# Even spreading of the indirect scatter and gather DMAs over the pipeline slots, with every ninth transfer cut into four 32-row pieces

A Trainium2 kernel in raw Bass, reviewed for correctness before it was run.

## The reference

~~~python
import numpy as np
import jax
import jax.numpy as jnp
def _softmax(x, axis=-1):
    return jax.nn.softmax(x, axis=axis)
def _gelu(x):
    return jax.nn.gelu(x, approximate=True)
def _silu(x):
    return jax.nn.silu(x)
def _sigmoid(x):
    return jax.nn.sigmoid(x)
def _layernorm(x, axis=-1, eps=1e-05):
    m = jnp.mean(x, axis=axis, keepdims=True)
    v = jnp.var(x, axis=axis, keepdims=True)
    return (x - m) / jnp.sqrt(v + eps)
def _scatter_add(tgt, idx, src, axis=0):
    return tgt.at[idx].add(src)
def _segment_sum(src, seg, n):
    return jax.ops.segment_sum(src, seg, n)
kernel_name = 'mk_prb_d1_jaxref_r8_855086'
def setup_inputs(seed: int=0):
    np.random.seed(seed)
    _w = jnp.asarray
    def _L0_attn_setup():
        import jax, jax.numpy as jnp
        import numpy as np
        DIM = 128
        NUM_HEADS = 16
        key = jax.random.key(seed)
        k_x, k_qw, k_qb, k_pw, k_pb = jax.random.split(key, 5)
        x = jax.random.normal(k_x, (2, 256, DIM), dtype=jnp.float32)
        s = 1.0 / np.sqrt(DIM)
        qkv_w = jax.random.uniform(k_qw, (3 * DIM, DIM), minval=-s, maxval=s, dtype=jnp.float32)
        qkv_b = jax.random.uniform(k_qb, (3 * DIM,), minval=-s, maxval=s, dtype=jnp.float32)
        proj_w = jax.random.uniform(k_pw, (DIM, DIM), minval=-s, maxval=s, dtype=jnp.float32)
        proj_b = jax.random.uniform(k_pb, (DIM,), minval=-s, maxval=s, dtype=jnp.float32)
        return {'x': x, 'qkv_w': qkv_w, 'qkv_b': qkv_b, 'proj_w': proj_w, 'proj_b': proj_b}
    _L0_attn_in = _L0_attn_setup()
    def _L0_ffn_setup():
        import jax, jax.numpy as jnp
        import numpy as np
        B, T, D, H, E, TOPK = (2, 256, 128, 512, 8, 2)
        def sq_relu(x):
            return jnp.square(jax.nn.relu(x))
        key = jax.random.key(seed)
        ks = jax.random.split(key, 6)
        s = 0.02
        return {'x': jax.random.normal(ks[0], (B, T, D), dtype=jnp.float32), 'W_router': jax.random.normal(ks[1], (D, E), dtype=jnp.float32) * s, 'W_up': jax.random.normal(ks[2], (E, D, H), dtype=jnp.float32) * s, 'W_down': jax.random.normal(ks[3], (E, H, D), dtype=jnp.float32) * s, 'W_sh_up': jax.random.normal(ks[4], (D, H), dtype=jnp.float32) * s, 'W_sh_down': jax.random.normal(ks[5], (H, D), dtype=jnp.float32) * s}
    _L0_ffn_in = _L0_ffn_setup()
    _d = {'L0_attn_x': _L0_attn_in['x'], 'L0_attn_qkv_w': _L0_attn_in['qkv_w'], 'L0_attn_qkv_b': _L0_attn_in['qkv_b'], 'L0_attn_proj_w': _L0_attn_in['proj_w'], 'L0_attn_proj_b': _L0_attn_in['proj_b'], 'L0_ffn_W_router': _L0_ffn_in['W_router'], 'L0_ffn_W_up': _L0_ffn_in['W_up'], 'L0_ffn_W_down': _L0_ffn_in['W_down'], 'L0_ffn_W_sh_up': _L0_ffn_in['W_sh_up'], 'L0_ffn_W_sh_down': _L0_ffn_in['W_sh_down']}
    _x0 = _d['L0_attn_x']
    _d['L0_attn_x'] = jax.random.normal(jax.random.fold_in(jax.random.key(seed), 1), (16, 256, 128), dtype=_x0.dtype)
    del _x0
    return _d
def reference(L0_attn_x, L0_attn_qkv_w, L0_attn_qkv_b, L0_attn_proj_w, L0_attn_proj_b, L0_ffn_W_router, L0_ffn_W_up, L0_ffn_W_down, L0_ffn_W_sh_up, L0_ffn_W_sh_down):
    def _L0_attn_ref(x, qkv_w, qkv_b, proj_w, proj_b):
        import jax, jax.numpy as jnp
        import numpy as np
        DIM = 128
        NUM_HEADS = 16
        B, N, C = x.shape
        H = NUM_HEADS
        D = C // H
        qkv = x @ qkv_w.T + qkv_b
        qkv = qkv.reshape(B, N, 3, H, D)
        q, k, v = (qkv[:, :, i].transpose(0, 2, 1, 3) for i in range(3))
        scale = D ** (-0.5)
        attn = jnp.einsum('bhnd,bhmd->bhnm', q, k) * scale
        attn = jax.nn.softmax(attn, axis=-1)
        out = jnp.einsum('bhnm,bhmd->bhnd', attn, v)
        out = out.transpose(0, 2, 1, 3).reshape(B, N, C)
        return out @ proj_w.T + proj_b
    def _L0_ffn_ref(x, W_router, W_up, W_down, W_sh_up, W_sh_down):
        import jax, jax.numpy as jnp
        import numpy as np
        B, T, D, H, E, TOPK = (2, 256, 128, 512, 8, 2)
        def sq_relu(x):
            return jnp.square(jax.nn.relu(x))
        Bb, Tt, Dd = x.shape
        x_flat = x.reshape(-1, Dd)
        N = x_flat.shape[0]
        logits = x_flat @ W_router
        probs = jax.nn.sigmoid(logits)
        topk_probs, topk_idx = jax.lax.top_k(probs, TOPK)
        topk_probs = topk_probs / (jnp.sum(topk_probs, axis=-1, keepdims=True) + 1e-06)
        combine = jnp.zeros((N, E), dtype=x.dtype).at[jnp.arange(N)[:, None], topk_idx].add(topk_probs)
        out = sq_relu(x_flat @ W_sh_up) @ W_sh_down
        for e in range(E):
            h = sq_relu(x_flat @ W_up[e])
            out = out + combine[:, e:e + 1] * (h @ W_down[e])
        return out.reshape(Bb, Tt, Dd)
    x = L0_attn_x
    xn = _layernorm(x, axis=-1)
    x = x + _L0_attn_ref(xn, L0_attn_qkv_w, L0_attn_qkv_b, L0_attn_proj_w, L0_attn_proj_b) + _L0_ffn_ref(xn, L0_ffn_W_router, L0_ffn_W_up, L0_ffn_W_down, L0_ffn_W_sh_up, L0_ffn_W_sh_down)
    return x
_drawn_inputs = setup_inputs
def setup_inputs(seed=0):
    import zlib
    import numpy as np
    out = dict(_drawn_inputs(seed))
    spreads = {}
    factors = {'L0_ffn_W_router': 3.229, 'L0_ffn_W_up': 3.105, 'L0_ffn_W_down': 2.84}
    for name, (base, spread) in spreads.items():
        noise = np.random.default_rng([zlib.crc32(name.encode()), seed]).standard_normal(out[name].shape)
        drawn = base * np.exp(spread * noise) if base else spread * noise
        out[name] = jnp.asarray(drawn.astype(out[name].dtype))
    for name, factor in factors.items():
        out[name] = (out[name] * factor).astype(out[name].dtype)
    return out
~~~

## The kernel before

This version passed the check below.

Parts that the change does not touch are left out, as marked.

~~~python
from contextlib import ExitStack
import concourse.bass as bass
from concourse import mybir
F32 = mybir.dt.float32
F32R = mybir.dt.float32r
I32 = mybir.dt.int32
ALU = mybir.AluOpType
ACT = mybir.ActivationFunctionType
AX_X = mybir.AxisListType.X
P = 128
B, T, D = 16, 256, 128
NH, HD = 16, 8
QUADS, LANES = 4, 4
TT = T // P
TILES = B * TT
E, H = 8, 512
HC = H // P
FFNS = E + 1
SCALE = HD ** -0.5
EPS = 1e-5
SLOTS = 8
VW = 32
ONE = 2 * HD
CHUNK = 4
CHUNKS = TILES // CHUNK
POOLED = 3
PARTS = 3
TOP = 31
BANDS = 3
PAIRS = TILES + E - 1
NT = 2 * PAIRS
LATE = FFNS - 4
ROUTED_AT = 8
TURN = {(-2, 3): 1, (-2, 5): 2, (-1, 0): 3, (-1, 2): 4, (-1, 4): 5, (-1, 6): 6, (-1, 7): 7}
ROUTE = {(-2, 2): 0, (-1, 1): 1, (-1, 3): 2, (-1, 4): 3, (-1, 5): 4, (-1, 7): 5, (0, 0): 6, (0, 1): 7}
CHOOSE = {(0, 3): (0, 1), (0, 4): (2,), (0, 5): (3,), (0, 6): (4,), (0, 7): (5,), (1, 0): (6,), (3, 0): (7,)}
PLACE = {(1, 2): 0, (1, 3): 1, (2, 2): 2, (3, 2): 3, (4, 2): 4}
FIRST = (1, 6)
SHARE = (2, 1, 1, 1, 1, 1, 1, 1)
EARLY = 1
GATHER = [(b, j) for b in range(ROUTED_AT + 1, B) for j in (0, 1, 2, 3, 3, 4, 5, 6, 7)]
FINAL = {divmod(max(b * SLOTS + j + 3, (c + 2) * SLOTS), SLOTS): c for c, (b, j) in enumerate(GATHER[3::4])}
RING = 3
WIDE = 256
FILL = {(-2, 3): 22, (-1, 0): 16}
def build(nc, x, wqkvT, bqkv, wprojT, bproj, w_router, w_up, w_down, w_sup, w_sdown, slots, results, out):
    with ExitStack() as ctx:
        def sb(name, shape, dt=F32):
            return ctx.enter_context(nc.sbuf_tensor(name, shape, dt))
        def bank(name, n=1):
            return ctx.enter_context(nc.psum_tensor(name, [P, 512 * n], F32))
        def sem(name):
            return ctx.enter_context(nc.semaphore(name))
        X = sb("X", [P, TILES, D])
        xT_hi = sb("xT_hi", [P, B * T], F32R)
        xT_lo = sb("xT_lo", [P, B * T], F32R)
        up_hi = sb("up_hi", [P, H], F32R)
# ... lines 58 to 69 left out
        ident = sb("ident", [P, P])
        bias = sb("bias", [P, 2])
        bias_rows = sb("bias_rows", [P, 2 * D])
        stats = sb("stats", [P, TILES, 6])
        mean_var = sb("mean_var", [P, TILES, 2])
        norms = sb("norms", [P, 4, TILES])
        chosen_rows = sb("chosen_rows", [P, 4, TILES])
        rank = sb("rank", [P, E])
        tile_counts = sb("tile_counts", [P, 6, E])
        tile_starts = sb("tile_starts", [P, TILES])
        block_index = sb("block_index", [1, PAIRS])
        block_expert = sb("block_expert", [1, PAIRS])
        block_up = sb("block_up", [1, PAIRS], I32)
        block_down = sb("block_down", [1, PAIRS], I32)
        place_of = sb("place_of", [P, 2, TILES], I32)
        pair_hi = sb("pair_hi", [P, 2, P], F32R)
        pair_lo = sb("pair_lo", [P, 2, P], F32R)
        gathered = sb("gathered", [P, RING, 2 * TT, D])
        resid = sb("resid", [P, 2, TT * D])
        early = sb("early", [P, EARLY, TT * D])
        later = sb("later", [P, 2, TILES * E])
        same = sb("same", [P, E])
        part_hi = sb("part_hi", [P, 2, 2, T], F32R)
        part_lo = sb("part_lo", [P, 2, 2, T], F32R)
        q_bands = sb("q_bands", [P, BANDS, QUADS, T], F32R)
        k_bands = sb("k_bands", [P, BANDS, QUADS, T], F32R)
        v_ones = sb("v_ones", [P, 2, TT, NH * VW])
        probs = sb("probs", [P, 4, 1024])
        maxes = sb("maxes", [P, 2, TT, LANES, 2])
        max_rows = sb("max_rows", [8, 2, T], F32R)
        out_raw = sb("out_raw", [P, 2, T])
# ... lines 101 to 105 left out
        rows = probs[0:1].rearrange("p a b -> p (a b)")
        sel = gathered[:, 0, 0:2, :]
        rawsh = out_raw[:].rearrange("p n t -> p (n t)")
        wst = gathered[:, 1].rearrange("p a d -> p (a d)")[:, 0:3 * D]
        xs = [a.rearrange("p (k d) -> p k d", d=D)[:, 2 * k:2 * k + 2]
              for a in (gathered[:, 1].rearrange("p a d -> p (a d)"), relu_T[:]) for k in range(2)]
        hr = probs[:, 0:2].rearrange("p r (c m) -> p r c m", c=HC)
        ys = gathered[:, 0]
        last_hidden = block_w[:].rearrange("p r (c m) -> p (r c) m", m=T)[:, 0:HC]
        tile_sums = gathered[:, 0, 2:4, :]
        counts = down_w[:, LATE:].rearrange("p e c d -> p (e c d)")[:, 6 * TILES * E:7 * TILES * E + E]
        def table(k):
            w = TILES * E
            return down_w[:, LATE:].rearrange("p e c d -> p (e c d)")[:, k * w:k * w + w].rearrange("p (t e) -> p t e", e=E)
        sbank = bank("sbank", 2)
        tbank = bank("tbank", 2)
# ... lines 122 to 155 left out
        logits_ready = sem("logits_ready")
        exp_logits_ready = sem("exp_logits_ready")
        dve_link = sem("dve_link")
        pool_link = sem("pool_link")
        expert_starts_ready = sem("expert_starts_ready")
        selectors_ready = sem("selectors_ready")
        same_ready = sem("same_ready")
        later_ready = sem("later_ready")
        tile_sums_done = sem("tile_sums_done")
        tile_sums_kept = sem("tile_sums_kept")
        counts_kept = sem("counts_kept")
        chosen_ready = sem("chosen_ready")
        counted = sem("counted")
        block_expert_ready = sem("block_expert_ready")
        places_ready = sem("places_ready")
        scattered = [sem("scattered0"), sem("scattered1")]
        pair_loaded = [sem(f"pair_loaded{c}") for c in range(4)]
        pair_turned = sem("pair_turned")
        pair_hi_ready = sem("pair_hi_ready")
        pair_lo_ready = sem("pair_lo_ready")
        block_up_done = sem("block_up_done")
        block_relu_ready = sem("block_relu_ready")
        block_squared = sem("block_squared")
        pair_down_done = sem("pair_down_done")
        result_ready = sem("result_ready")
        result_stored = [sem("result_stored0"), sem("result_stored1")]
        rows_gathered = [sem(f"rows_gathered{c}") for c in range(RING)]
        batch_final = sem("batch_final")
        first_expert_added = sem("first_expert_added")
        resid_loaded = [sem("resid_loaded0"), sem("resid_loaded1")]
        resid_biased = sem("resid_biased")
# ... lines 187 to 219 left out
        def has_end(b):
            return 1 <= b <= B
        def has_values(b):
            return 0 <= b < B
        def has_maxima(b):
            return -1 <= b < B - 1
        def has_projections(b):
            return b < B - 2
        ITERATIONS = range(-2, B + 1)
        def steps(step, eng):
# ... lines 230 to 237 left out
        def has(p):
            return not isinstance(p, int) or 0 <= p < PAIRS
        block = ctx.enter_context(nc.Block())
        @block.sync
        def _(sp):
# ... lines 243 to 246 left out
            tokens(0, 0, 4)
            for k, (dst, src) in enumerate(((wst[:], wqkvT), (rows[0:1, 0:384], bqkv), (rows[0:1, 384:512], bproj),
                                            (wrouter[:], w_router))):
                sp.dma_start(dst, src).then_inc(weights_loaded[k], 16)
# ... lines 251 to 255 left out
            sp.dma_start(down_w[:, 0], w_sdown.rearrange("(c p) d -> p c d", p=P)).then_inc(shared_down_loaded, 16)
            rows_of = wprojT.rearrange("(n g q d) c -> n q g d c", n=2, g=2, q=LANES)
            for n in range(2):
                for q in range(LANES):
                    for g in range(2):
                        to = 64 * n + 16 * q + HD * g
                        sp.dma_start(wproj[to:to + HD], rows_of[n, q, g]).then_inc(weights_loaded[4], 16)
            sp.wait_ge(bands_set, 2)
            def residual(b):
# ... lines 265 to 268 left out
            def bands(c):
                r = c % 2
                sp.wait_ge(qk_hi_ready, c + 1)
                if c == 1:
                    sp.wait_ge(slots_zeroed, 32)
                wait(sp, scores_T_done, (c - BANDS + 1) * SLOTS)
                place(c, q_bands, part_hi[:, r, 0, :], 0)
                place(c, q_bands, part_hi[:, r, 0, :], 2)
# ... lines 277 to 288 left out
            def body(b):
# ... lines 290 to 293 left out
                if has_maxima(b):
                    maxima(b + 1, 0)
                    if b != ROUTED_AT:
                        wait(sp, batch_added, b)
                        residual(b + 1)
                for j in range(SLOTS):
                    if (b, j) in FINAL:
                        store(FINAL[b, j])
            row = sp.alloc_register("expert_row")
            up_rows = w_up.rearrange("e p h -> (e p) h")
            def load_w(q, slot):
                sp.reg_load(row, block_up[0:1, bass.ds(q, 1)])
                sp.dma_start(block_w[:, slot, :], up_rows[bass.ds(sp.snap(row, min_val=0, max_val=(E - 1) * P), P), :]
                             ).then_inc(block_w_loaded[slot], 16)
            def routed():
                sp.wait_ge(scattered[0], 16 * TILES)
                sp.wait_ge(scattered[1], 16 * TILES)
                def load(q, slot):
                    rows_ = slots[bass.ds(q * 2 * P, 2 * P), :].rearrange("(k p) d -> p k d", p=P)
                    sp.dma_start(xs[slot], rows_).then_inc(pair_loaded[slot], 16)
                def load_next(q, slot):
                    sp.wait_ge(pair_turned, q + 1)
                    load(q + 4, slot)
                    sp.wait_ge(block_lo_ready, q + 1)
                    load_w(q + 4, slot)
                def store_result(q, r):
                    sp.wait_ge(result_ready, q + 1)
                    rows_ = results[bass.ds(q * 2 * P, 2 * P), :].rearrange("(k p) d -> p k d", p=P)
                    sp.dma_start(rows_, ys[:, 2 * r:2 * r + 2, :]).then_inc(result_stored[r], 16)
                for q in range(4):
                    if q == 2:
                        sp.wait_ge(batch_projected, ROUTED_AT)
                    load(q, q)
                sp.wait_ge(batch_added, ROUTED_AT)
                residual(ROUTED_AT + 1)
                for q in range(2):
                    load_next(q, q)
                rounds = (PAIRS - 8) // 4
                with sp.Fori(0, rounds) as i:
                    for c in range(2, 6):
                        load_next(i * 4 + c, c % 4)
                        store_result(i * 4 + (c - 2), c % 2)
                for q in range(2 + 4 * rounds, PAIRS - 4):
                    load_next(q, q % 4)
                    store_result(q - 2, q % 2)
                for q in range(PAIRS - 6, PAIRS):
                    store_result(q, q % 2)
            for b in ITERATIONS:
                body(b)
                if b in (1, 2, 4, 5):
                    if b == 4:
                        sp.wait_ge(places_ready, 2)
                    for e in {1: range(2), 2: range(2, 4), 4: range(4, 6), 5: range(6, 8)}[b]:
                        sp.dma_start(down_w[:, e + 1], w_down[e].rearrange("(c p) d -> p c d", p=P)).then_inc(down_loaded, 16)
                if b == 6:
                    for q in range(4):
                        load_w(q, q)
                if b == ROUTED_AT:
                    routed()
            for c in range(len(FINAL), B):
                store(c)
            sp.wait_ge(stored, 16 * B)
        @block.gpsimd
        def _(pool):
            nc.gpsimd.memset(ident[:], 0.0).then_inc(ident_ready, 1)
            pool.wait_ge(ident_ready, 1)
            nc.gpsimd.affine_select(out=ident[:], in_=ident[:], compare_op=ALU.not_equal, fill=1.0, base=0,
                                    pattern=[[-1, P]], channel_multiplier=1).then_inc(ident_ready, 1)
            nc.gpsimd.memset(k_bands[:].bitcast(F32), 1.0).then_inc(bands_set, 1)
            nc.gpsimd.memset(v_ones[:], 0.0).then_inc(v_ones_set, 1)
            pool.wait_ge(v_ones_set, 1)
            nc.gpsimd.memset(v_ones[:].rearrange("p r t (h c) -> p (r t h) c", c=VW)[:, :, ONE:ONE + 1], 1.0).then_inc(v_ones_set, 1)
            def selectors():
                nc.gpsimd.memset(sel, 1.0).then_inc(selectors_ready, 1)
                pool.wait_ge(selectors_ready, 1)
                nc.gpsimd.affine_select(out=sel[:, 0, :], in_=sel[:, 0, :], compare_op=ALU.is_gt, fill=0.0, base=0,
                                        pattern=[[1, P]], channel_multiplier=-1).then_inc(selectors_ready, 1)
                nc.gpsimd.iota(tile_starts[:], pattern=[[2 * P, TILES]], base=0, channel_multiplier=0,
                               allow_small_or_imprecise_dtypes=True).then_inc(selectors_ready, 1)
                nc.gpsimd.iota(block_index[:], pattern=[[1, PAIRS]], base=0, channel_multiplier=0,
                               allow_small_or_imprecise_dtypes=True).then_inc(selectors_ready, 1)
            def add_bias(b):
                pool.wait_ge(resid_loaded[b % 2], 16 * (b // 2 + 1))
                x2 = resid[:, b % 2, :].rearrange("p (t d) -> p t d", t=TT)
                nc.gpsimd.tensor_tensor(x2, x2, bias_rows[:, D:].unsqueeze(1).to_broadcast([P, TT, D]),
                                        ALU.add).then_inc(resid_biased, 1)
            def after_scores(b, j):
                pool.wait_ge(scores_T_done, b * SLOTS + j + 1)
            def dispatch(n):
                t, k = n // 2, n % 2
                r, c = t // TT % 2, t // TT // 2
                if n % (2 * TT) == 0 and c:
                    pool.wait_ge(scattered[r], 64 * c)
                pool.indirect_dma_start(
                    out=slots, out_offset=bass.IndirectOffsetOnAxis(ap=place_of[:, k, t:t + 1], axis=0),
                    in_=X[:, t, :], in_offset=None).then_inc(scattered[r], 16)
            def collect(n):
                c, k, t = n // 4, n // 2 % 2, n % 2
                if n % 4 == 0 and c >= RING:
                    pool.wait_ge(batch_final, c - RING + 1)
                pool.indirect_dma_start(
                    out=gathered[:, c % RING, k * TT + t, :], out_offset=None, in_=results,
                    in_offset=bass.IndirectOffsetOnAxis(ap=place_of[:, k, c * TT + t:c * TT + t + 1], axis=0),
                ).then_inc(rows_gathered[c % RING], 16)
            def split(src):
                nc.gpsimd.tensor_copy(up_hi[:], src).then_inc(up_hi_ready, 1)
                pool.wait_ge(up_hi_ready, 1)
                nc.gpsimd.tensor_tensor(up_lo[:], src, up_hi[:].bitcast(F32), ALU.subtract).then_inc(up_lo_ready, 1)
            selectors()
            pool.wait_ge(same_ready, 1)
            for h in range(2):
                nc.gpsimd.tensor_copy(later[:, h, 0:TILES * E].rearrange("p (t e) -> p t e", e=E),
                                      same[:].unsqueeze(1).to_broadcast([P, TILES, E])).then_inc(later_ready, 1)
                pool.wait_ge(later_ready, 2 * h + 1)
                nc.gpsimd.affine_select(out=later[:, h, 0:TILES * E], in_=later[:, h, 0:TILES * E], compare_op=ALU.is_gt, fill=0.0,
                                        base=-P * h, pattern=[[1, TILES * E]], channel_multiplier=-1).then_inc(later_ready, 1)
            pool.wait_ge(shared_up_loaded, 16)
            split(rawsh)
            pool.wait_ge(rstd_ready, 3)
            for c in range(CHUNKS - POOLED, CHUNKS):
                for t in range(CHUNK * c, CHUNK * c + CHUNK):
# ... lines 415 to 418 left out
            def link(ins):
                links[0] += 1
                ins.then_inc(pool_link, 1)
                pool.wait_ge(pool_link, links[0])
            def place():
                spot, work, halves, spots = table(0), table(3), table(4), chosen_rows[:, 2, :].unsqueeze(2)
                pool.wait_ge(expert_starts_ready, 1)
                link(nc.gpsimd.tensor_tensor(spot, table(6), tile_counts[:, 4, :].unsqueeze(1).to_broadcast([P, TILES, E]), ALU.add))
                for k in range(2):
                    link(nc.gpsimd.tensor_tensor(work, spot, table(1 + k), ALU.mult))
                    link(nc.gpsimd.tensor_tensor(halves[:, :, 0:4], work[:, :, 0:4], work[:, :, 4:8], ALU.add))
                    link(nc.gpsimd.tensor_tensor(halves[:, :, 4:6], halves[:, :, 0:2], halves[:, :, 2:4], ALU.add))
                    link(nc.gpsimd.tensor_tensor(spots, halves[:, :, 4:5], halves[:, :, 5:6], ALU.add))
                    nc.gpsimd.tensor_copy(place_of[:, k, :], chosen_rows[:, 2, :]).then_inc(places_ready, 1)
                    pool.wait_ge(places_ready, k + 1)
            pool.wait_ge(bias_ready, 1)
            sent, fetched = 0, 0
            for b in range(B):
                if b < 2:
                    add_bias(b)
                if b == FIRST[0]:
                    place()
                    pool.wait_ge(slots_zeroed, 32)
                if b == ROUTED_AT + 1:
                    for r in range(2):
                        pool.wait_ge(result_stored[r], 16 * ((PAIRS + 1 - r) // 2))
                for j in range(SLOTS):
                    if b > 1 and j == 3:
                        add_bias(b)
                    for k in range(SHARE[j]):
                        if FIRST <= (b, j) < (ROUTED_AT + 1, 0) and sent < 2 * TILES:
                            if k == 0:
                                after_scores(b, j)
                            dispatch(sent)
                            sent += 1
                    if b > ROUTED_AT:
                        after_scores(b, j)
                        for _ in range(GATHER.count((b, j))):
                            collect(fetched)
                            fetched += 1
            for n in range(fetched, 4 * B):
                collect(n)
        @block.scalar
        def _(act):
            def high_part(c):
                act.wait_ge(chunk_turned, c + 1)
                nc.scalar.activation(xT_hi[:, 512 * c:512 * c + 512], t_half[c % 2], ACT.Copy).then_inc(xT_hi_ready, 1)
            def roots(k, t0, t1):
                act.wait_ge(variances_ready, k)
                nc.scalar.activation(norms[:, 1, t0:t1], norms[:, 0, t0:t1], ACT.Sqrt).then_inc(roots_ready, 1)
            def standardise(c):
                for t in range(CHUNK * c, CHUNK * c + CHUNK):
                    ins = nc.scalar.activation(X[:, t, :], X[:, t, :], ACT.Identity, bias=norms[:, 2, t:t + 1],
                                               scale=norms[:, 1, t:t + 1])
                ins.then_inc(scaled_ready, 1)
            def prepare(c):
                if c == 1:
# ... lines 476 to 488 left out
            def after(b):
                if b == -2:
                    act.wait_ge(bands_set, 2)
                    some, all_ = 2 * QUADS * T, NT * D
                    src = q_bands[:, 1:3].rearrange("p c g t -> p (c g t)").bitcast(F32)
                    dst = slots.rearrange("(p t) d -> p (t d)", p=P)
                    act.dma_start(dst[:, 0:4 * some].rearrange("p (n w) -> p n w", w=some),
                                  src.unsqueeze(1).to_broadcast([P, 4, some])).then_inc(slots_zeroed, 16)
# ... lines 497 to 530 left out
            def relu(c, n):
                act.wait_ge(up_done, 2 * c + n + 1)
                if n == 0:
                    wait(act, hidden1_ready, c)
                else:
                    act.wait_ge(hidden0_ready, c + 1)
                nc.scalar.activation(relu_T[:], fbank[:], ACT.Relu).then_inc(relu_ready, 1)
# ... lines 538 to 545 left out
            def body(b):
                F, A, N, Q = has_end(b), has_values(b), has_maxima(b), has_projections(b)
                for j in range(SLOTS):
                    if A:
                        act.wait_ge(scores_T_done, b * SLOTS + j + 1)
                        wait(act, values_done, b * QUADS + j // 2 - 1)
                        nc.scalar.activation(probs[:, j % 4, :], tbank[:], ACT.Exp, scale=SCALE).then_inc(exps_ready, 1)
# ... lines 553 to 603 left out
        def _(dve):
# ... lines 605 to 609 left out
            def statistics(t0, t1):
# ... lines 611 to 617 left out
                dve.wait_ge(dve_link, chain[0])
                nc.vector.tensor_scalar(norms[:, 0, t0:t1], mean_var[:, t0:t1, 1], EPS, None, ALU.add).then_inc(variances_ready, 1)
            def inverse_roots(k, t0, t1):
                dve.wait_ge(roots_ready, k)
# ... lines 622 to 683 left out
            Xf = X[:].rearrange("p t d -> p (t d)")
            def bc(ap):
                return ap.unsqueeze(2).to_broadcast([P, TILES, E])
            ends = tile_counts[:, 3, :]
            def choose(j):
                p, work, rest = table(0), table(3), table(4)
                wt = rank[:].unsqueeze(1).to_broadcast([P, TILES, E])
                def best(k, src):
                    link(nc.vector.tensor_reduce(chosen_rows[:, k, :], src, AX_X, ALU.max))
                    link(nc.vector.tensor_tensor(work, src, bc(chosen_rows[:, k, :]), ALU.is_equal))
                    link(nc.vector.tensor_tensor(work, work, wt, ALU.mult))
                def first(k):
                    link(nc.vector.tensor_reduce(chosen_rows[:, 2, :], work, AX_X, ALU.max))
                    link(nc.vector.tensor_tensor(table(1 + k), work, bc(chosen_rows[:, 2, :]), ALU.is_equal))
# ... lines 698 to 706 left out
                if j == 3:
                    first(0)
                if j == 4:
                    link(nc.vector.scalar_tensor_tensor(out=rest, in0=table(1), scalar=-2.0, in1=p, op0=ALU.mult, op1=ALU.add))
                if j == 5:
                    best(1, rest)
                if j == 6:
                    first(1)
                    nc.vector.tensor_tensor(table(5), table(1), table(2), ALU.add).then_inc(chosen_ready, 1)
                if j == 7:
                    dve.wait_ge(places_ready, 2)
                    link(nc.vector.tensor_tensor(chosen_rows[:, 2, :], chosen_rows[:, 0, :], chosen_rows[:, 1, :], ALU.add))
                    link(nc.vector.tensor_scalar(chosen_rows[:, 2, :], chosen_rows[:, 2, :], 1e-6, None, ALU.add))
                    link(nc.vector.reciprocal(chosen_rows[:, 3, :], chosen_rows[:, 2, :]))
                    for k in range(2):
                        link(nc.vector.tensor_tensor(chosen_rows[:, k, :], chosen_rows[:, k, :], chosen_rows[:, 3, :], ALU.mult))
            def place(j):
# ... lines 724 to 731 left out
                if j == 1:
                    for c in range(3):
                        step = 1 << c
                        nc.vector.tensor_copy(tile_counts[:, c + 1, 0:step], tile_counts[:, c, 0:step])
                        link(nc.vector.tensor_tensor(tile_counts[:, c + 1, step:], tile_counts[:, c, step:], tile_counts[:, c, 0:E - step], ALU.add))
                    nc.vector.tensor_scalar(tile_counts[:, 4, 1:E], ends[:, 0:E - 1], float(2 * P), None, ALU.mult).then_inc(expert_starts_ready, 1)
                if j == 2:
                    nc.vector.memset(block_expert[:], 0.0).then_inc(block_expert_ready, 1)
# ... lines 740 to 744 left out
                if j == 4:
                    nc.vector.tensor_scalar(block_down[:], block_expert[:], 1.0, float(H), ALU.add, ALU.mult).then_inc(block_expert_ready, 1)
                    nc.vector.tensor_scalar(block_up[:], block_expert[:], float(P), None, ALU.mult).then_inc(block_expert_ready, 1)
            def low_qk(c):
                dve.wait_ge(qk_hi_ready, c + 1)
# ... lines 750 to 754 left out
            def row_maxima(c, j):
                g, pair = j // 2, j % 2
                dve.wait_ge(scores_done, c * SLOTS + j + 1)
                wait(dve, maxes_turned, 2 * (c - 1) + g // 2 + 1)
                nc.vector.tensor_reduce(maxes[:, g // 2, :, 2 * pair:2 * pair + 2, g % 2].rearrange("p t q -> p q t"),
                                        sbank[:].rearrange("p (q t k) -> p q t k", q=2, t=TT), AX_X, ALU.max,
                                        negate=True).then_inc(maxes_ready, 1)
            def hidden1(c):
# ... lines 763 to 779 left out
                wait(dve, attn_turned, c)
                m = wbank[:, 0:TT * P].rearrange("p (t q c) -> p t q c", t=TT, q=LANES)
                nc.vector.reciprocal(recips[:, n, :].rearrange("p (t q g) -> p t q g", t=TT, q=LANES), m[:, :, :, ONE::HD]).then_inc(recips_ready, 1)
                dve.wait_ge(recips_ready, 2 * c + n + 1)
                for t in range(TT):
                    ins = nc.vector.tensor_tensor(
                        attn[:, t, 64 * n:64 * n + 64].rearrange("p (q g d) -> p q g d", q=LANES, g=2),
                        m[:, t, :, 0:ONE].rearrange("p q (g d) -> p q g d", g=2),
                        recips[:, n, :].rearrange("p (t q g) -> p t q g", t=TT, q=LANES)[:, t].unsqueeze(3).to_broadcast([P, LANES, 2, HD]),
                        ALU.mult)
                ins.then_inc(attn_ready, 1)
            def add_batch(c):
                dve.wait_ge(batch_projected, c + 1)
                dve.wait_ge(resid_biased, c + 1)
                if c >= EARLY:
                    dve.wait_ge(scattered[c % 2], (c // 2 + 1) * 64)
                if c < B - 1:
                    nc.vector.tensor_tensor(early[:, c, :] if c < EARLY else Xf[:, c * TT * D:(c + 1) * TT * D], fbank[:, 0:T],
                                            resid[:, c % 2, :], ALU.add).then_inc(batch_added, 1)
                else:
                    nc.vector.tensor_tensor(X[:, c * TT:c * TT + TT, :], sbank[:].rearrange("p (t w) -> p t w", t=TT)[:, :, 0:D],
                                            resid[:, c % 2, :].rearrange("p (t d) -> p t d", t=TT), ALU.add).then_inc(batch_added, 1)
            def first_expert(c):
                dve.wait_ge(batch_added, c + 1)
                dve.wait_ge(rows_gathered[c % RING], (c // RING + 1) * 64)
                for t in range(TT):
                    o = X[:, c * TT + t, :]
                    nc.vector.scalar_tensor_tensor(out=o, in0=gathered[:, c % RING, t, :], scalar=chosen_rows[:, 0, c * TT + t:c * TT + t + 1],
                                                   in1=early[:, c, t * D:t * D + D] if c < EARLY else o, op0=ALU.mult, op1=ALU.add).then_inc(first_expert_added, 1)
            def second_expert(c):
                dve.wait_ge(first_expert_added, (c + 1) * TT)
                for t in range(TT):
                    o = X[:, c * TT + t, :]
                    ins = nc.vector.scalar_tensor_tensor(out=o, in0=gathered[:, c % RING, TT + t, :], scalar=chosen_rows[:, 1, c * TT + t:c * TT + t + 1],
                                                         in1=o, op0=ALU.mult, op1=ALU.add)
                ins.then_inc(batch_final, 1)
            def body(b):
                F, A, N, Q = has_end(b), has_values(b), has_maxima(b), has_projections(b)
                for j in range(SLOTS):
                    if (b, j) in TURN:
                        prepare(TURN[b, j])
                    for k in CHOOSE.get((b, j), ()):
                        choose(k)
                    if (b, j) in PLACE:
                        place(PLACE[b, j])
                    if N:
                        row_maxima(b + 1, j)
                    if (b, j) in FINAL:
                        first_expert(FINAL[b, j])
                    if divmod(b * SLOTS + j - 1, SLOTS) in FINAL:
                        second_expert(FINAL[divmod(b * SLOTS + j - 1, SLOTS)])
                    if j == 2 and Q:
                        low_qk(b + 2)
                    if j == 3 and F:
                        normalise(b - 1, 1)
                    if j in (2, 4) and b == B - 1:
                        last_squares(j // 2 - 1)
                    if j == 4 and F and A:
                        hidden1(b - 1)
                    if j == 5 and N:
                        keep_values(b + 1)
                    if j == 6 and A:
                        normalise(b, 0)
                    if j == 7 and F:
                        add_batch(b - 1)
            def wait_any(s, n):
                if not isinstance(n, int) or n > 0:
                    dve.wait_ge(s, n)
            def step(p, i, c):
# ... lines 849 to 864 left out
            for b in ITERATIONS:
                body(b)
                if b == -1:
                    low_part(CHUNKS - 1)
                if b == ROUTED_AT:
                    steps(step, dve)
            for c in range(len(FINAL), B):
                first_expert(c)
                second_expert(c)
        @block.tensor
        def _(pe):
            def three(o, lh, ll, rh, rl):
                nc.tensor.matmul(o, lh, rl, start=True, stop=False)
                nc.tensor.matmul(o, ll, rh, start=False, stop=False)
                return nc.tensor.matmul(o, lh, rh, start=False, stop=True)
            def transposed(c):
                if c == 0:
                    pe.wait_ge(tokens_ready, 1)
                elif c < CHUNKS - POOLED:
                    pe.wait_ge(scaled_ready, c)
                else:
                    pe.wait_ge(pooled_ready, c + 1 - (CHUNKS - POOLED))
                wait(pe, xT_lo_ready, c - 1)
# ... lines 888 to 890 left out
            def route(c):
                pe.wait_ge(wrouter_split, 1)
                pe.wait_ge(xT_lo_ready, c + 1)
                for t in range(CHUNK * c, CHUNK * c + CHUNK):
                    cols = slice(t * P, t * P + P)
                    ins = three(fbank[:, t * E:t * E + WIDE], xT_hi[:, cols], xT_lo[:, cols], w_hi[:, 0:WIDE], w_lo[:, 0:WIDE])
                ins.then_inc(logits_ready, 1)
# ... lines 898 to 913 left out
            def sum_tiles():
# ... lines 915 to 918 left out
                ins.then_inc(tile_sums_done, 1)
            def count():
                pe.wait_ge(tile_sums_kept, 1)
                pe.wait_ge(later_ready, 4)
# ... lines 923 to 971 left out
            def last_up(n):
                pe.wait_ge(maxes_ready, B * SLOTS)
                for k in range(2):
                    w = slice((2 * n + k) * P, (2 * n + k + 1) * P)
# ... lines 976 to 992 left out
            def turn_maxima(c, n):
                pe.wait_ge(maxes_ready, c * SLOTS + 4 * n + 4)
                for t in range(TT):
                    a = T * (1 - n) + t * P
# ... lines 997 to 1003 left out
            def values(c, g):
                pe.wait_ge(exps_ready, c * SLOTS + 2 * g + 2)
                if g == 0:
                    pe.wait_ge(v_ready, c + 1)
# ... lines 1008 to 1017 left out
            def scores(b, j):
                N, A = has_maxima(b), has_values(b)
                g, pair = j // 2, j % 2
                r, r1 = b % BANDS, (b + 1) % BANDS
                if N:
                    if j == 0:
                        pe.wait_ge(bands_placed[(b + 1) % 2], 96 * ((b + 1) // 2 + 1))
                    wait(pe, maxes_ready, (b + 1) * SLOTS + j)
                if A:
                    if j == 0:
                        pe.wait_ge(maxes_placed[0], 16 * (b + 1))
                    if j == 4:
                        pe.wait_ge(maxes_placed[1], 16 * (b + 1))
                    wait(pe, exps_ready, b * SLOTS + j)
                for t in range(TT):
                    s = slice(t * P, t * P + P)
# ... lines 1034 to 1047 left out
            def body(b):
                F, A, N, Q = has_end(b), has_values(b), has_maxima(b), has_projections(b)
# ... lines 1050 to 1154 left out
            def routed():
                pe.wait_ge(maxes_ready, (ROUTED_AT + 2) * SLOTS)
                pe.wait_ge(exps_ready, (ROUTED_AT + 1) * SLOTS)
                pe.wait_ge(qk_lo_ready, ROUTED_AT + 3)
                pe.wait_ge(v_ready, ROUTED_AT + 2)
                pe.wait_ge(attn_ready, 2 * ROUTED_AT + 1)
                pe.wait_ge(max_rows_ready, 2 * ROUTED_AT + 3)
                pe.wait_ge(batch_added, ROUTED_AT)
                pe.wait_ge(block_expert_ready, 2)
                pe.wait_ge(down_loaded, 16 * E)
# ... lines 1165 to 1171 left out
def kernel(L0_attn_x, L0_attn_qkv_w, L0_attn_qkv_b, L0_attn_proj_w, L0_attn_proj_b, L0_ffn_W_router,
# ... lines 1173 to 1184 left out
    args = [nc.dram_tensor(n, a.shape, F32, kind="ExternalInput").ap() for n, a in arrays.items()]
    out = nc.dram_tensor("out_0", (B, T, D), F32, kind="ExternalOutput").ap()
    slots = nc.dram_tensor("slots", (NT * P, D), F32, kind="Internal").ap()
    results = nc.dram_tensor("results", (NT * P, D), F32, kind="Internal").ap()
# ... lines 1189 to 1191 left out
~~~

## The change

The routed-expert scatter and gather issue nine 128-row indirect DMAs per eight score slots, so one slot in eight used to carry two of them. The new `schedule` keeps one whole transfer per slot and cuts every ninth into four 32-partition quarters, issued over the last four slots of the group. Offsets for the three upper quarters are copied once to partitions 0–31 in `place_low`, since those quarters take their index column from there. Scatter completion moves from two semaphores to four, and `parts` computes the cumulative thresholds with the extra pieces counted.

~~~diff
--- before.py
+++ after.py
@@ -35,12 +35,22 @@
 ROUTE = {(-2, 2): 0, (-1, 1): 1, (-1, 3): 2, (-1, 4): 3, (-1, 5): 4, (-1, 7): 5, (0, 0): 6, (0, 1): 7}
 CHOOSE = {(0, 3): (0, 1), (0, 4): (2,), (0, 5): (3,), (0, 6): (4,), (0, 7): (5,), (1, 0): (6,), (3, 0): (7,)}
 PLACE = {(1, 2): 0, (1, 3): 1, (2, 2): 2, (3, 2): 3, (4, 2): 4}
 FIRST = (1, 6)
-SHARE = (2, 1, 1, 1, 1, 1, 1, 1)
 EARLY = 1
-GATHER = [(b, j) for b in range(ROUTED_AT + 1, B) for j in (0, 1, 2, 3, 3, 4, 5, 6, 7)]
-FINAL = {divmod(max(b * SLOTS + j + 3, (c + 2) * SLOTS), SLOTS): c for c, (b, j) in enumerate(GATHER[3::4])}
+def schedule(first, last):
+    out = {}
+    for s in range(first, last):
+        g, i = divmod(s - first, SLOTS)
+        n = 9 * g + i + i // 6
+        out[divmod(s, SLOTS)] = [(n, None)] + ([(9 * g + 6, i - 4)] if i >= 4 else [])
+    return {s: [(n, q) for n, q in v if n < 4 * B] for s, v in out.items()}
+SEND = schedule(FIRST[0] * SLOTS + FIRST[1], (ROUTED_AT + 1) * SLOTS)
+GATHER = schedule((ROUTED_AT + 1) * SLOTS, B * SLOTS)
+def parts(c, ring):
+    return sum(4 if n % 9 == 6 else 1 for d in range(c % ring, c + 1, ring) for n in range(4 * d, 4 * d + 4))
+LAST_OF = {n // 4: s for s, v in sorted(GATHER.items()) for n, _ in v}
+FINAL = {divmod(max(b * SLOTS + j + 3, (c + 2) * SLOTS), SLOTS): c for c, (b, j) in LAST_OF.items() if c < B - 1}
 RING = 3
 WIDE = 256
 FILL = {(-2, 3): 22, (-1, 0): 16}
 def build(nc, x, wqkvT, bqkv, wprojT, bproj, w_router, w_up, w_down, w_sup, w_sdown, slots, results, out):
@@ -81,8 +91,9 @@
         block_expert = sb("block_expert", [1, PAIRS])
         block_up = sb("block_up", [1, PAIRS], I32)
         block_down = sb("block_down", [1, PAIRS], I32)
         place_of = sb("place_of", [P, 2, TILES], I32)
+        place_low = sb("place_low", [32, 3, 2 * TILES], I32)
         pair_hi = sb("pair_hi", [P, 2, P], F32R)
         pair_lo = sb("pair_lo", [P, 2, P], F32R)
         gathered = sb("gathered", [P, RING, 2 * TT, D])
         resid = sb("resid", [P, 2, TT * D])
@@ -167,9 +178,10 @@
         chosen_ready = sem("chosen_ready")
         counted = sem("counted")
         block_expert_ready = sem("block_expert_ready")
         places_ready = sem("places_ready")
-        scattered = [sem("scattered0"), sem("scattered1")]
+        places_moved = sem("places_moved")
+        scattered = [sem(f"scattered{c}") for c in range(4)]
         pair_loaded = [sem(f"pair_loaded{c}") for c in range(4)]
         pair_turned = sem("pair_turned")
         pair_hi_ready = sem("pair_hi_ready")
         pair_lo_ready = sem("pair_lo_ready")
@@ -305,10 +317,10 @@
                 sp.reg_load(row, block_up[0:1, bass.ds(q, 1)])
                 sp.dma_start(block_w[:, slot, :], up_rows[bass.ds(sp.snap(row, min_val=0, max_val=(E - 1) * P), P), :]
                              ).then_inc(block_w_loaded[slot], 16)
             def routed():
-                sp.wait_ge(scattered[0], 16 * TILES)
-                sp.wait_ge(scattered[1], 16 * TILES)
+                for c in range(B - 4, B):
+                    sp.wait_ge(scattered[c % 4], 16 * parts(c, 4))
                 def load(q, slot):
                     rows_ = slots[bass.ds(q * 2 * P, 2 * P), :].rearrange("(k p) d -> p k d", p=P)
                     sp.dma_start(xs[slot], rows_).then_inc(pair_loaded[slot], 16)
                 def load_next(q, slot):
@@ -339,8 +351,13 @@
                 for q in range(PAIRS - 6, PAIRS):
                     store_result(q, q % 2)
             for b in ITERATIONS:
                 body(b)
+                if b == FIRST[0]:
+                    sp.wait_ge(places_ready, 2)
+                    for q in range(3):
+                        sp.dma_start(place_low[:, q, :], place_of[32 * q + 32:32 * q + 64].rearrange("p k t -> p (k t)")
+                                     ).then_inc(places_moved, 16)
                 if b in (1, 2, 4, 5):
                     if b == 4:
                         sp.wait_ge(places_ready, 2)
                     for e in {1: range(2), 2: range(2, 4), 4: range(4, 6), 5: range(6, 8)}[b]:
@@ -378,24 +395,28 @@
                 nc.gpsimd.tensor_tensor(x2, x2, bias_rows[:, D:].unsqueeze(1).to_broadcast([P, TT, D]),
                                         ALU.add).then_inc(resid_biased, 1)
             def after_scores(b, j):
                 pool.wait_ge(scores_T_done, b * SLOTS + j + 1)
-            def dispatch(n):
-                t, k = n // 2, n % 2
-                r, c = t // TT % 2, t // TT // 2
-                if n % (2 * TT) == 0 and c:
-                    pool.wait_ge(scattered[r], 64 * c)
-                pool.indirect_dma_start(
-                    out=slots, out_offset=bass.IndirectOffsetOnAxis(ap=place_of[:, k, t:t + 1], axis=0),
-                    in_=X[:, t, :], in_offset=None).then_inc(scattered[r], 16)
-            def collect(n):
-                c, k, t = n // 4, n // 2 % 2, n % 2
-                if n % 4 == 0 and c >= RING:
+            def rows_of(q):
+                return slice(0, P) if q is None else slice(32 * q, 32 * q + 32)
+            def places(k, t, q):
+                if q is None or q == 0:
+                    return bass.IndirectOffsetOnAxis(ap=place_of[0:32 if q == 0 else P, k, t:t + 1], axis=0)
+                pool.wait_ge(places_moved, 48)
+                return bass.IndirectOffsetOnAxis(ap=place_low[:, q - 1, k * TILES + t:k * TILES + t + 1], axis=0)
+            def dispatch(n, q):
+                t, k, c, rows_ = n // 2, n % 2, n // 4, rows_of(q)
+                if n % 4 == 0 and c >= 4:
+                    pool.wait_ge(scattered[c % 4], 16 * parts(c - 4, 4))
+                at = places(k, t, q)
+                pool.indirect_dma_start(out=slots, out_offset=at, in_=X[rows_, t, :], in_offset=None).then_inc(scattered[c % 4], 16)
+            def collect(n, q):
+                c, k, t, rows_ = n // 4, n // 2 % 2, n % 2, rows_of(q)
+                if c >= RING and (n % 4 == 0 or n % 9 == 6):
                     pool.wait_ge(batch_final, c - RING + 1)
-                pool.indirect_dma_start(
-                    out=gathered[:, c % RING, k * TT + t, :], out_offset=None, in_=results,
-                    in_offset=bass.IndirectOffsetOnAxis(ap=place_of[:, k, c * TT + t:c * TT + t + 1], axis=0),
-                ).then_inc(rows_gathered[c % RING], 16)
+                at = places(k, c * TT + t, q)
+                pool.indirect_dma_start(out=gathered[rows_, c % RING, k * TT + t, :], out_offset=None, in_=results,
+                                        in_offset=at).then_inc(rows_gathered[c % RING], 16)
             def split(src):
                 nc.gpsimd.tensor_copy(up_hi[:], src).then_inc(up_hi_ready, 1)
                 pool.wait_ge(up_hi_ready, 1)
                 nc.gpsimd.tensor_tensor(up_lo[:], src, up_hi[:].bitcast(F32), ALU.subtract).then_inc(up_lo_ready, 1)
@@ -431,9 +452,8 @@
                     link(nc.gpsimd.tensor_tensor(spots, halves[:, :, 4:5], halves[:, :, 5:6], ALU.add))
                     nc.gpsimd.tensor_copy(place_of[:, k, :], chosen_rows[:, 2, :]).then_inc(places_ready, 1)
                     pool.wait_ge(places_ready, k + 1)
             pool.wait_ge(bias_ready, 1)
-            sent, fetched = 0, 0
             for b in range(B):
                 if b < 2:
                     add_bias(b)
                 if b == FIRST[0]:
@@ -444,21 +464,16 @@
                         pool.wait_ge(result_stored[r], 16 * ((PAIRS + 1 - r) // 2))
                 for j in range(SLOTS):
                     if b > 1 and j == 3:
                         add_bias(b)
-                    for k in range(SHARE[j]):
-                        if FIRST <= (b, j) < (ROUTED_AT + 1, 0) and sent < 2 * TILES:
-                            if k == 0:
-                                after_scores(b, j)
-                            dispatch(sent)
-                            sent += 1
-                    if b > ROUTED_AT:
+                    if SEND.get((b, j)) or (b, j) in GATHER:
                         after_scores(b, j)
-                        for _ in range(GATHER.count((b, j))):
-                            collect(fetched)
-                            fetched += 1
-            for n in range(fetched, 4 * B):
-                collect(n)
+                    for n, q in SEND.get((b, j), ()):
+                        dispatch(n, q)
+                    for n, q in GATHER.get((b, j), ()):
+                        collect(n, q)
+            for n in range(9 * (B - ROUTED_AT - 1), 4 * B):
+                collect(n, None)
         @block.scalar
         def _(act):
             def high_part(c):
                 act.wait_ge(chunk_turned, c + 1)
@@ -791,18 +806,18 @@
             def add_batch(c):
                 dve.wait_ge(batch_projected, c + 1)
                 dve.wait_ge(resid_biased, c + 1)
                 if c >= EARLY:
-                    dve.wait_ge(scattered[c % 2], (c // 2 + 1) * 64)
+                    dve.wait_ge(scattered[c % 4], 16 * parts(c, 4))
                 if c < B - 1:
                     nc.vector.tensor_tensor(early[:, c, :] if c < EARLY else Xf[:, c * TT * D:(c + 1) * TT * D], fbank[:, 0:T],
                                             resid[:, c % 2, :], ALU.add).then_inc(batch_added, 1)
                 else:
                     nc.vector.tensor_tensor(X[:, c * TT:c * TT + TT, :], sbank[:].rearrange("p (t w) -> p t w", t=TT)[:, :, 0:D],
                                             resid[:, c % 2, :].rearrange("p (t d) -> p t d", t=TT), ALU.add).then_inc(batch_added, 1)
             def first_expert(c):
                 dve.wait_ge(batch_added, c + 1)
-                dve.wait_ge(rows_gathered[c % RING], (c // RING + 1) * 64)
+                dve.wait_ge(rows_gathered[c % RING], 16 * parts(c, RING))
                 for t in range(TT):
                     o = X[:, c * TT + t, :]
                     nc.vector.scalar_tensor_tensor(out=o, in0=gathered[:, c % RING, t, :], scalar=chosen_rows[:, 0, c * TT + t:c * TT + t + 1],
                                                    in1=early[:, c, t * D:t * D + D] if c < EARLY else o, op0=ALU.mult, op1=ALU.add).then_inc(first_expert_added, 1)
~~~

## The check

The check is the build for the chip, then a run in the instruction-level simulator with its race detector on. The run must end, and the outputs must be finite and agree with the reference within bounds. The ways it can end:

A. it passes
B. a data race: two accesses to the same memory (SBUF, PSUM or DRAM) that nothing orders, a PSUM bank conflict among them
C. a semaphore race: a wait that different increments can meet, or an increment or clear that is not ordered with a wait and can change what the wait sees
D. deadlock or hang: instructions wait on each other for ever, whether the build finds the cycle, the simulator stops, or the run times out
E. NaN or inf turns up in an output or on the way
F. wrong values: finite, but they differ from the reference by more than the check allows
G. a read of memory that was never written or still holds another tile's data, or an access out of bounds
H. the build refuses the kernel: no space, an operand or instruction that the hardware rules do not allow, or a check of the builder such as low-precision accumulation
I. the chip stops the program with an error

## The review, before the run

**Coverage.** Within a group, `n = 9 * g + i + i // 6` gives 0–5, 7, 8, and the quarters of 6 go out at i = 4..7. `SEND` runs over steps 14..71. Groups 0–6 cover n = 0..62, n = 63 falls at (8,6), and 64 is filtered out. `GATHER` covers 0..62 in 56 steps, and the tail loop collects 63. Nothing is skipped or repeated.

**Offsets.** `place_low[:, q]` receives `place_of[32q+32:32q+64]` flattened as (k t). It is read at `k * TILES + t` with `q - 1`, which matches. SP waits `places_ready` 2 before the copies, and Pool waits `places_moved` 48, the total of three DMAs. The first use is 6q1 at (2,3). SP reaches the copies after `body(1)`, whose `batch_added` wait needs only batch 0. No cycle.

**FINAL.** Last issue steps relative to 72 are 3, 7, 10, 15, 17, 21, 24, 28, 31, 35, 39, 42, 47, 49, 53. Adding 3, with the `(c + 2) * SLOTS` floor, gives 15 distinct increasing keys ending at (16,0). `len(FINAL)` stays 15 and the second-expert steps exist.

**Gather ring.** A transfer of chunk c waits `batch_final` c−2 when `n % 4 == 0 or n % 9 == 6`. The second clause matters because a first quarter is issued before n = 9g+5. `batch_final` implies that `first_expert` of the earlier chunk took its full `16 * parts(c, RING)`. This protects both the `gathered` slot and `rows_gathered`. The tightest waits are 24q0 (step 20, final at 19) and 60q0 (step 52, final at 51). Both are satisfiable.

**Scatter semaphores, the least trusted place.** `dispatch` waits before reusing a semaphore only under `if n % 4 == 0 and c >= 4`. That assumes the chunk's first transfer is issued first. The quartered n with c ≥ 4 are:
- 24 and 60 are themselves chunk starts, so each quarter waits.
- 42 has its start, 40, issued just before it in the same step.
- 51 has its start, 48, issued one step earlier.
- 33 has n % 4 = 1. Group 3 issues 27, 28, 29, 30, 31, **33q0**, **32**, 33q1, and so on. So 33q0 precedes its chunk start and takes no wait.

33q0 belongs to chunk 8 and increments `scattered[0]`. The previous user is chunk 4, n = 16..19, issued at steps 28..31. No Pool wait between there and step 42 covers `scattered[0]`; the waits at 20, 24 and 28 are on the other three semaphores. `after_scores(5, 2)` does not help in the visible code, because the DVE wait covering chunk 4 is `add_batch(4)` at (5,7), step 47.

Chunks 0 and 4 should bring the count to 16·8 = 128. Two waits expect exactly that: the one before n = 32, and `dve.wait_ge(scattered[c % 4], 16 * parts(c, 4))` for c = 4. With 33q0 in flight the available total is 144. Either wait can therefore be met by 33q0 in place of n = 18 or 19. `add_batch(4)` could then overwrite X tile 9 while transfer 19 still reads it.

The Trainium skill's page "DMA: Bandwidth & Descriptors" says DMAs on one queue are not ordered in completion, and asks for one semaphore per in-flight slot. The earlier `dispatch` always waited before reuse. In simulated time chunk 4 finishes long before, so the values would be right. An ordering detector should still object.

**Other checks.** SP's four final `scattered` waits equal the full totals. Writes to X for batch 0 go through `early`. Slot rows and zeroing order are unchanged. `place_low` costs 768 bytes per partition; the hidden allocations leave a small space risk. An index column on partitions 0–31 with data on a higher quadrant is a small legality risk.

What could save the version is a detector that treats the Pool queue as strictly ordered.

Chances: A 0.20, B 0.07, C 0.63, D 0.02, E 0.01, F 0.02, G 0.01, H 0.03, I 0.01.

Forecast: C

## The result

The version failed with a semaphore race.

~~~text
SemaphoreRace: Pool (I-912) waits for semaphore $155 scattered0 >= 128, which can be met by Pool (I-832) (incremented it to 112), Pool (I-836) (incremented it to 128) and also by Pool (I-836) (incremented it to 128), Pool (I-906) (incremented it to 144): on hardware the wait may pass after either.
~~~

## The repair

A later version passed the same check. Against the failing version:

~~~diff
--- before.py
+++ after.py
@@ -399,26 +399,28 @@
             def rows_of(q):
                 return slice(0, P) if q is None else slice(32 * q, 32 * q + 32)
             def places(k, t, q):
                 if q is None or q == 0:
                     return bass.IndirectOffsetOnAxis(ap=place_of[0:32 if q == 0 else P, k, t:t + 1], axis=0)
                 pool.wait_ge(places_moved, 48)
                 return bass.IndirectOffsetOnAxis(ap=place_low[:, q - 1, k * TILES + t:k * TILES + t + 1], axis=0)
             def dispatch(n, q):
                 t, k, c, rows_ = n // 2, n % 2, n // 4, rows_of(q)
-                if n % 4 == 0 and c >= 4:
+                if c >= 4 and c not in sent:
                     pool.wait_ge(scattered[c % 4], 16 * parts(c - 4, 4))
+                sent.add(c)
                 at = places(k, t, q)
                 pool.indirect_dma_start(out=slots, out_offset=at, in_=X[rows_, t, :], in_offset=None).then_inc(scattered[c % 4], 16)
             def collect(n, q):
                 c, k, t, rows_ = n // 4, n // 2 % 2, n % 2, rows_of(q)
-                if c >= RING and (n % 4 == 0 or n % 9 == 6):
+                if c >= RING and c not in fetched:
                     pool.wait_ge(batch_final, c - RING + 1)
+                fetched.add(c)
                 at = places(k, c * TT + t, q)
                 pool.indirect_dma_start(out=gathered[rows_, c % RING, k * TT + t, :], out_offset=None, in_=results,
                                         in_offset=at).then_inc(rows_gathered[c % RING], 16)
             def split(src):
                 nc.gpsimd.tensor_copy(up_hi[:], src).then_inc(up_hi_ready, 1)
                 pool.wait_ge(up_hi_ready, 1)
                 nc.gpsimd.tensor_tensor(up_lo[:], src, up_hi[:].bitcast(F32), ALU.subtract).then_inc(up_lo_ready, 1)
             selectors()
             pool.wait_ge(same_ready, 1)
@@ -447,18 +449,19 @@
                 link(nc.gpsimd.tensor_tensor(spot, table(6), tile_counts[:, 4, :].unsqueeze(1).to_broadcast([P, TILES, E]), ALU.add))
                 for k in range(2):
                     link(nc.gpsimd.tensor_tensor(work, spot, table(1 + k), ALU.mult))
                     link(nc.gpsimd.tensor_tensor(halves[:, :, 0:4], work[:, :, 0:4], work[:, :, 4:8], ALU.add))
                     link(nc.gpsimd.tensor_tensor(halves[:, :, 4:6], halves[:, :, 0:2], halves[:, :, 2:4], ALU.add))
                     link(nc.gpsimd.tensor_tensor(spots, halves[:, :, 4:5], halves[:, :, 5:6], ALU.add))
                     nc.gpsimd.tensor_copy(place_of[:, k, :], chosen_rows[:, 2, :]).then_inc(places_ready, 1)
                     pool.wait_ge(places_ready, k + 1)
             pool.wait_ge(bias_ready, 1)
+            sent, fetched = set(), set()
             for b in range(B):
                 if b < 2:
                     add_bias(b)
                 if b == FIRST[0]:
                     place()
                     pool.wait_ge(slots_zeroed, 32)
                 if b == ROUTED_AT + 1:
                     for r in range(2):
                         pool.wait_ge(result_stored[r], 16 * ((PAIRS + 1 - r) // 2))
~~~

## Which parts matter

Each of these was run through the same check:

- only the part of the repair at lines 456 to 456 (from `for b in range(B):`) of the failing version: failed with a semaphore race, as before
- the repair without its part at lines 408 to 410 (from `if n % 4 == 0 and c >= 4:`) of the failing version: failed with a semaphore race, as before
- the repair without its part at lines 414 to 416 (from `if c >= RING and (n % 4 == 0 or n % 9 == 6):`) of the failing version: passed the check

## Why

**Cause.** The two parts of `schedule` that matter here are `out[divmod(s, SLOTS)] = [(n, None)] + ([(9 * g + 6, i - 4)] if i >= 4 else [])` and `n = 9 * g + i + i // 6`. They issue the first quarter of transfer 9g+6 at i = 4, before the whole transfer 9g+5 at i = 5. For g = 3 these are transfers 33 and 32. Both belong to chunk 8, since `c` is `n // 4`, and 32 is the first number of that chunk.

`dispatch` waits before it reuses a semaphore only under `if n % 4 == 0 and c >= 4:`. The condition takes the lowest number of a chunk to be its first issue. Quarter 33q0 has 33 % 4 = 1, so it takes no wait and increments `scattered[0]` directly.

**Arithmetic.** `scattered[0]` serves chunks 0, 4, 8 and 12.
- Chunk 0 adds 4 × 16 = 64.
- Chunk 4 is transfers 16 to 19. None is cut, so in issue order they bring the count to 80, 96, 112 and 128.
- 33q0, issued at step 42, brings it to 144.
- Transfer 32 comes at step 43, and its wait is for 16 × `parts(4, 4)` = 16 × 8 = 128.

The message names these values. I-832 (112) and I-836 (128) fit transfers 18 and 19, I-906 (144) fits 33q0, and I-912 fits the wait before transfer 32. With 33q0 in flight, 144 is available to a wait for 128. The wait can pass with one of chunk 4's transfers still incomplete. Pool's waits at transfers 20, 24 and 28 are for chunks 1 to 3, whose last piece, 15q3 (step 29), was issued before transfers 18 and 19 (steps 30 and 31), so none shows that 18 and 19 have landed.

The wait in `add_batch(4)`, `dve.wait_ge(scattered[c % 4], 16 * parts(c, 4))`, expects the same 128 and has the same weakness. The message does not name it.

The other quartered transfers from chunk 4 on do not have this order. Transfers 24 and 60 start their chunks; 42 and 51 are issued after 40 and 48.

**The repair.** `if c >= 4 and c not in sent:` with `sent.add(c)` puts the wait on whichever transfer of a chunk is issued first. It now stands before 33q0. At that point only chunks 0 and 4 have ever incremented `scattered[0]`, for exactly 128, so passing means that all eight transfers have landed. Since 33q0 starts only after that, the DVE wait for 128 is exact as well. This cures the ordering fault; it does not merely quiet the checker.

The runs decide which parts count. Without the `dispatch` part the race remains. The initialisation `sent, fetched = set(), set()` alone fails as before; it only supplies the sets that the new conditions use. Without the `collect` part the version passes. The old condition there, `(n % 4 == 0 or n % 9 == 6)`, under `c >= RING` already made every quarter from chunk 3 on wait on `batch_final`, so that edit tidies repeated waits and has no part in the fault.

**Not settled.** The tool's output holds one report, so it does not show whether the DVE wait would also have been reported. Nothing shows whether the failing version's output values were right.

## On a chip

It could do harm: the Trainium skill's page "DMA: Bandwidth & Descriptors" says that with two DMAs in flight on one semaphore, the later one's early engine completions can fill the count before the earlier one has landed. `add_batch(4)` could then overwrite X tile 9 while a scatter still reads it. By the code, chunk 4's last transfer is issued at step 31 and 33q0 at step 42, so the window looks narrow; no chip run is shown.

## The review in hindsight

The forecast was right, and so was the cause. The deciding step was to list every quartered transfer with c ≥ 4 and ask whether its chunk start had already been issued: "So 33q0 precedes its chunk start and takes no wait." The review then counted the semaphore, giving 128 expected and 144 available, which are the values in the tool's message. It named both waits for that value, one of which the tool reported.

Its reading of the gather side also held. It found that the `n % 9 == 6` clause covers a first quarter issued before 9g+5, and the run that leaves the old `collect` condition in place passes.

One point was passed over quickly: "24 and 60 are themselves chunk starts, so each quarter waits." The later quarters repeat a wait on a semaphore that the first quarter is already incrementing. That is harmless because the first quarter's wait has already closed the older chunk, but the review does not say so.

## What to carry to other kernels

When a change reorders or splits transfers that share a counting semaphore, look for guards keyed to an index, such as `n % 4 == 0`, and list the real issue order to see whether that index still comes first. A reuse wait must stand before the first increment of the new user, not before its lowest-numbered one. For each cumulative wait, add up every increment, landed or in flight, that can have been issued by the time it runs; if the total exceeds the awaited value and no earlier wait made the older transfers finish before the newer ones were issued, the wait can pass with an older transfer unfinished.
